# A change to a kernel

A Trainium2 kernel in raw Bass. Each change is traced through the code before it is run; then its result is given, and at the end why.

## The inputs

From the reference program:

~~~python
kernel_name = 'mk_conv_seq_d2_conv_nchw512_101b3e'
~~~

The reference program's inputs, by name, type and shape:

~~~text
x: float32 [8, 512, 32, 32]
L0_conv_gn_w: float32 [512]
L0_conv_gn_b: float32 [512]
L0_conv_qkv_w: float32 [1536, 512]
L0_conv_qkv_b: float32 [1536]
L0_conv_proj_w: float32 [512, 512]
L0_conv_proj_b: float32 [512]
L1_conv_wq: float32 [512, 512]
L1_conv_wk: float32 [512, 512]
L1_conv_wv: float32 [512, 512]
L1_conv_wo: float32 [512, 512]
L1_conv_ln_w: float32 [512]
L1_conv_ln_b: float32 [512]
~~~

## The kernel

This version passes the check below. Parts that the changes do not touch are left out, as marked.

~~~python
from contextlib import ExitStack
from dataclasses import dataclass
import numpy as np
import concourse.bass as bass
from concourse import mybir
ALU = mybir.AluOpType
ACT = mybir.ActivationFunctionType
F32 = mybir.dt.float32
F32R = mybir.dt.float32r
AX_X = mybir.AxisListType.X
P = 128
HALF = 512
BATCH, C, N = 8, 512, 1024
CT = C // P
NT = N // P
HEADS, HD = 8, 64
PAIRS = HEADS // 2
GROUP = C // 32
GN_EPS = 1e-5
ATT_SCALE = HD ** -0.5
class Count:
    def __init__(self, keys, step=1):
        self.value = {k: (n + 1) * step for n, k in enumerate(keys)}
        assert len(self.value) == len(keys)
    def __call__(self, key):
        return self.value[key]
ALL_HEADS, ALL_PAIRS = BATCH * HEADS, BATCH * PAIRS
STEPS = NT
TILES = ALL_HEADS * STEPS
# ... lines 30 to 50 stand in the diff
        if kind == 0 and g > 0:
            o = [("o", b0 - 1, t, i) for t in range(CT) for i in range(2)]
            for s in range(7):
                put(b, 1 + s, o[s])
            put(a + 2, 0, o[7])
# ... lines 56 to 73 stand in the diff
def piece_index(piece):
    return "vqko".index(piece[0]) * PAIRS + piece[-1] % PAIRS
PIECES = list(dict.fromkeys(piece_of(u) for u in UNIT_ORDER if u[0] in "vkqo" and u[0] != "vt"))
W_SLOTS = 2
FRESH = [m for m, piece in enumerate(PIECES) if piece_index(piece) not in map(piece_index, PIECES[:m])]
EARLY = 5
V_ORDER = [u for u in UNIT_ORDER if u[0] == "v"]
V_BEFORE = {u: w[1:] for w, u in zip(V_ORDER, V_ORDER[1:])}
def last_unit(piece):
    return (*piece, 1)
AHEAD = 3
def max_tile(h, s):
    if s < AHEAD:
        return h, NT - AHEAD + s
    return (h + 1, s - AHEAD) if h + 1 < ALL_HEADS else None
def before(h, s):
    return (h, s - 1) if s else (h - 1, STEPS - 1)
BANKS = 3
READ_BEHIND = dict(m=12, k=18, q=18, v=12, vt=18, o=14, g=10)
FREE_STEPS = {(h, s) for h in range(ALL_HEADS) for s in range(STEPS) if max_tile(h, s) and (h, s) not in PARTS}
POOL_PAIR = (1, 2)
def bank_events():
    at, begin, end = 0, {}, {}
    def take(e, columns):
        nonlocal at
        begin.setdefault(e, at)
        at += columns
        end[e] = at
    for u in PROLOGUE:
        take(u, 12)
    for h in range(ALL_HEADS):
        for s in range(STEPS):
            at += 6
            if (h, s) in FREE_STEPS:
                take(("m", *max_tile(h, s)), 2)
            else:
                at += 2
            for u, parts in PARTS.get((h, s), []):
                take(u, {"g": 1, "vt": 2}.get(u[0], 12 * len(parts) // len(UNIT_PARTS)))
            at += 4
    for u in EPILOGUE:
        take(u, 12)
    return begin, end
def assign_banks():
    begin, end = bank_events()
    lives = [[] for _ in range(BANKS)]
    for e in begin:
        if e[0] == "m":
            for i in POOL_PAIR:
                lives[i].append(e)
    def read(e):
        return end[e] + READ_BEHIND[e[0]]
    def clash(e, w):
        if begin[e] < end[w] and begin[w] < end[e]:
            return 1000
        return max(0, min(read(e), read(w)) - max(begin[e], begin[w]))
    bank, had = {}, {}
    for e in begin:
        if e[0] != "m":
            near = [[w for w in lives[i] if abs(begin[w] - begin[e]) < 100] for i in range(BANKS)]
            i = min(range(BANKS), key=lambda i: (sum(clash(e, w) for w in near[i]), i not in POOL_PAIR,
                                                 max([read(w) for w in near[i] if begin[w] < begin[e]], default=0)))
            bank[e] = i
            lives[i].append(e)
    for e in begin:
        where = POOL_PAIR if e[0] == "m" else (bank[e],)
        had[e] = [max((w for w in lives[i] if begin[w] < begin[e]), key=begin.get, default=None) for i in where]
    return bank, had
BANK, HAD_BANK = assign_banks()
def q_slot(h):
    return h % 3
def k_slot(h):
    return h % 4
@dataclass
class FirstLayer:
    ctx: ExitStack
    programs: dict
    shared: dict
    signals: dict
FIRST = []
def attention_layer(nc, x, w_pieces, bias_half, bias_v, bias_o, gn_wb, x1, consts):
    ident, gmat, s_const = consts
    ctx, places = ExitStack(), ExitStack()
    def sb(name, shape, dt=F32):
        return places.enter_context(nc.sbuf_tensor(name, shape, dt))
    def sem(name):
        return ctx.enter_context(nc.semaphore(name))
    wh = sb("w_high", [P, W_SLOTS, CT * P], F32R)
    wl = sb("w_low", [P, W_SLOTS, CT * P], F32R)
    xs = sb("x_tiles", [P, CT, N])
    hh = sb("h_high", [P, CT, N], F32R)
    hl = sb("h_low", [P, CT, N], F32R)
    k1 = sb("k_high_low", [P, 4, N], F32R)
    k2 = sb("k_high_one", [P, 4, N], F32R)
    q1 = sb("q_high_high", [P, 3, N], F32R)
    q2 = sb("q_low_max", [P, 3, N], F32R)
    v1 = sb("v_high", [P, 2, NT, 3, HD], F32R)
    v2 = sb("v_low", [P, 2, NT, 3, HD], F32R)
    ph = sb("p_high", [P, 2, N], F32R)
    pl = sb("p_low", [P, 2, N], F32R)
    p_full = sb("p_full", [P, 2, N])
    nd = sb("num_den", [P, 2, N])
    on = sb("o_normed", [P, N])
    oh = sb("o_high", [P, PAIRS, N], F32R)
    ol = sb("o_low", [P, PAIRS, N], F32R)
    v32 = sb("v_full", [P, HALF])
    sb("spare_small", [P, 2, 2, NT])
    mtop = sb("row_max_top", [P, 2, NT], F32R)
    bh = sb("bias_qk", [HD, 3 * HEADS])
    par = sb("columns", [P, 4, CT])
    bv, bo, gn_w, gn_b = (par[:, i, :] for i in range(4))
    bst = sb("bn_parts", [P, 2, 6])
    mv = sb("mean_var", [P, CT, 2])
    carry = sb("carry", [P, 1])
    gs = sb("gn_small", [P, 9, CT])
    dcol = sb("den_columns", [P, 2, NT])
    rcol = sb("rec_columns", [P, 2, NT])
    rrow = nc.dram_tensor("rec_rows", [2, N], F32).ap()
    w_split = nc.dram_tensor("w_split", [4 * PAIRS, 2, P, CT * P], F32).ap()
    tiles = ctx.enter_context(nc.psum_tensor("tiles", [P, 4, N], F32))
    ring, pv = tiles[:, 0:2, :], tiles[:, 2, HALF:N]
    banks = [tiles[:, 2, 0:HALF], tiles[:, 3, 0:HALF], tiles[:, 3, HALF:N]]
    raw2 = xs[:, :, :].rearrange("p c n -> p (c n)").rearrange("p (w m o) -> p w m o", w=2, m=CT)
    wv_p, wo_p = (t[:, :, :].rearrange("p c n -> p (c n)").rearrange("p (a m o) -> p a m o", a=2, m=CT)
                  for t in (hh, hl))
    s_unit, s_sc, s_max, s_phu, s_plu = (sem(n) for n in ("s_unit", "s_sc", "s_max", "s_phu", "s_plu"))
    s_ph, s_p32, s_kqh, s_v32, s_vh, s_nd, s_oh, s_hh, s_rawh = (
        sem(n) for n in ("s_ph", "s_p32", "s_kqh", "s_v32", "s_vh", "s_nd", "s_oh", "s_hh", "s_rawh"))
    s_mrow = [sem(f"s_mrow{i}") for i in range(2)]
# ... lines 203 to 209 stand in the diff
    s_raw2, s_raw2h, s_raw2l = sem("s_prod_raw"), sem("s_prod_high"), sem("s_prod_low")
    s_w = [sem(f"s_w{i}") for i in range(W_SLOTS)]
    s_twin = {(kind, i): sem(f"s_twin_{kind}{i}") for kind in "kq" for i in range(2)}
    s_dcol, s_rrow, s_rb = ([sem(f"{n}{a}") for a in range(2)] for n in ("s_dcol", "s_rrow", "s_rb"))
    s_xin = [sem(f"s_xin{i}") for i in range(CT)]
    s_xout = [sem(f"s_xout{i}") for i in range(CT)]
    s_par = sem("s_par")
    unit = Count(UNIT_ORDER)
    kq = Count([u for u in UNIT_ORDER if u[0] in ("k", "q")])
    vv = Count([u for u in UNIT_ORDER if u[0] == "v"])
    vt = Count([u for u in UNIT_ORDER if u[0] == "vt"])
    oo = Count([u for u in UNIT_ORDER if u[0] == "o"])
    bn2 = Count([(b, t, i) for b in range(BATCH) for t in range(CT) for i in range(2)])
    bt = Count([(b, t) for b in range(BATCH) for t in range(CT)])
    gst = Count([(b, w) for b in range(BATCH) for w in ("dev", "mean", "sq", "esum", "var", "ws", "bs")])
    in_turn = []
    for b in range(BATCH):
        in_turn += ([("r", b - 2)] if b > 1 else []) + [("x", b)]
    xin = Count(in_turn + [("r", BATCH - 2), ("r", BATCH - 1)], 16)
    xout = Count(list(range(BATCH)), 16)
    def fill_of(u):
        return banks[BANK[u]]
    def maxima(h, i):
        return h * NT + i + 1
    def max_place(h, s):
        return tiles[:, 3, :] if (h, s) in FREE_STEPS else ring[:, (h * STEPS + s + 1) % 2, :]
    h32 = Count([(0, 0)] + [(b, t) for b in range(1, BATCH) for t in range(CT)])
    def place(w):
        if w < W_SLOTS:
            return on[:, w * HALF:(w + 1) * HALF], wh[:, w, :], wl[:, w, :]
        if w < EARLY:
            a, cols = (w - W_SLOTS) // 2, slice((w % 2) * HALF, (w % 2 + 1) * HALF)
            return nd[:, a, cols], ph[:, a, cols], pl[:, a, cols]
        i = (w - EARLY) % 2
        return (xs[:, 2 * i, 0:HALF], xs[:, 2 * i, HALF:N].bitcast(F32R), xs[:, 2 * i + 1, 0:HALF].bitcast(F32R))
    def place_use(w):
        return (w, 1) if w < EARLY else (EARLY + (w - EARLY) % 2, (w - EARLY) // 2 + 1)
    def tensor(pe, then):
        mm = nc.tensor.matmul
        def fill_free(u):
            for w in HAD_BANK[u]:
                if w is not None:
                    bank_read(w)
        def bank_read(w):
            if w[0] == "m":
                pe.wait_ge(s_mx, maxima(*w[1:]))
            elif w[0] == "g":
                pe.wait_ge(s_gst, gst((w[1], "mean" if w[2] == 0 else "var")))
            elif w[0] == "v":
                pe.wait_ge(s_v32, vv(w))
            elif w[0] == "vt":
                pe.wait_ge(s_vl, vt(w))
            elif w[0] == "o":
                pe.wait_ge(s_x1, oo(w))
# ... lines 264 to 269 stand in the diff
            slot = m % W_SLOTS
            high, low = (oh, ol) if u[0] == "o" else (hh, hl)
            if 0 in parts:
                if m < W_SLOTS:
                    pe.wait_ge(s_rawh, m + 1)
                    pe.wait_ge(s_rawl, m + 1)
                else:
                    pe.wait_ge(s_w[slot], 32 * (m // W_SLOTS))
                if u[0] == "o":
                    pe.wait_ge(s_ol, PAIRS * (u[1] + 1))
# ... lines 280 to 286 stand in the diff
                w1, w2 = wh[:, slot, c * P:(c + 1) * P], wl[:, slot, c * P:(c + 1) * P]
# ... lines 288 to 294 stand in the diff
            fill_free(u)
            pe.wait_ge(s_v32, vv(("v", u[1], u[2])))
            for j in range(NT // 2):
                last = nc.tensor.transpose(fill[:, j * P:(j + 1) * P], v32[:, j * P:(j + 1) * P], ident[:, :])
            last.then_inc(s_unit, 1)
        def group_sums(u):
            fill = fill_of(u)
            fill_free(u)
            if u[2] == 0:
                pe.wait_ge(s_mv, bt((u[1], CT - 1)))
                src = mv[:, :, 0]
            else:
                pe.wait_ge(s_gst, gst((u[1], "esum")))
                src = gs[:, 3, :]
            mm(fill[:, 0:CT], gmat[:, :], src, start=True, stop=True).then_inc(s_unit, 1)
        def unit_work(u, parts=UNIT_PARTS):
            if u[0] == "g":
                group_sums(u)
            elif u[0] == "vt":
                turn_v(u)
            else:
                project(u, parts)
        def max_products(h, i, out):
            first = (i // 4) * HALF + i % 4
            for n in range(2):
                last = mm(out[:, n * HALF:(n + 1) * HALF], q1[:, q_slot(h), first:first + HALF - 3:4],
                          k1[:, k_slot(h), n * HALF:(n + 1) * HALF], start=True, stop=True)
            last.then_inc(s_max, 1)
        def take_first_max(i):
            if i % 4 == 0:
                pe.wait_ge(s_kqh, kq(("q", 0, i // 4)))
                pe.wait_ge(s_twin["q", i // 4], 32)
                pe.wait_ge(s_kql, kq(("k", 0, 1)))
            if i > 1:
                pe.wait_ge(s_mx, i - 1)
            max_products(0, i, ring[:, i % 2, :])
        def take_max(h, i, at):
            g = h // 2
            if h % 2 == 0 and i == 0:
                pe.wait_ge(s_kql, kq(("k", g, 1)))
            if h % 2 == 0 and i % 4 == 0:
                pe.wait_ge(s_kqh, kq(("q", g, i // 4)))
                pe.wait_ge(s_twin["q", i // 4], 32 * (g + 1))
            t = at[0] * STEPS + at[1]
            if at in FREE_STEPS:
                fill_free(("m", h, i))
            elif t > 0:
# ... lines 342 to 344 left out
            max_products(h, i, max_place(*at))
        def scores(h, s):
            t, wk, wq = h * STEPS + s, k_slot(h), q_slot(h)
# ... lines 348 to 361 left out
            for n in range(2):
                mm(out[:, n * HALF:(n + 1) * HALF], k1[:, wk, keys[n]], q1[:, wq, queries], start=True, stop=False)
            if s % 4 == 0:
                pe.wait_ge(s_mrow[s // 4], 16 * (h + 1))
            for n in range(2):
                last = mm(out[:, n * HALF:(n + 1) * HALF], k2[0:HD + 1, wk, keys[n]], q2[0:HD + 1, wq, queries],
                          start=False, stop=True)
            last.then_inc(s_sc, 1)
        def weights_of(v, t, n):
            h, j = t // STEPS, 2 * (t % 4) + n
            return v[:, (h // 2) % 2, j, h % 2:h % 2 + 2, :].rearrange("p a d -> p (a d)")
        def weigh_high(t):
            if t % 4 == 0 and t > 0:
                pe.wait_ge(s_nd, t // 4)
            if t % (2 * STEPS) == 0:
                pe.wait_ge(s_vl, vt(("vt", t // (2 * STEPS), 1)))
            pe.wait_ge(s_ph, t + 1)
            for n in range(2):
                p = ph[:, t % 2, n * HALF:(n + 1) * HALF]
                mm(pv[:, :], weights_of(v1, t, n), p, start=(t % 4 == 0 and n == 0), stop=False)
                last = mm(pv[:, :], weights_of(v2, t, n), p, start=False, stop=False)
            last.then_inc(s_phu, 1)
        def weigh_low(t):
            pe.wait_ge(s_pl, t + 1)
            for n in range(2):
                last = mm(pv[:, :], weights_of(v1, t, n), pl[:, t % 2, n * HALF:(n + 1) * HALF],
                          start=False, stop=(t % 4 == 3 and n == 1))
            last.then_inc(s_plu, 1)
        def step(h, s):
            t = h * STEPS + s
# ... lines 392 to 397 left out
            for u, parts in PARTS.get((h, s), []):
                unit_work(u, parts)
# ... lines 400 to 410 left out
        for h in range(ALL_HEADS):
            for s in range(STEPS):
                step(h, s)
# ... lines 414 to 416 left out
        def last_output(t, out):
# ... lines 418 to 420 left out
            pe.wait_ge(s_ol, ALL_PAIRS)
            pe.wait_ge(s_oh, ALL_PAIRS)
            for i in range(2):
                cols = slice(i * HALF, (i + 1) * HALF)
                for c in range(CT):
# ... lines 426 to 428 left out
                    last = mm(out[:, cols], w2, oh[:, c, cols], start=False, stop=(c == CT - 1))
                last.then_inc(s_unit, 1)
        then(pe, last_output)
    def scalar(act, then):
# ... lines 433 to 441 left out
            act.wait_ge(s_sc, t + 1)
            if t > 1:
                act.wait_ge(s_phu, t - 1)
            nc.scalar.activation(ph[:, r, :], ring[:, r, :], ACT.Exp, scale=ATT_SCALE).then_inc(s_ph, 1)
            if t > 1:
                act.wait_ge(s_pl, t - 1)
            nc.scalar.activation(p_full[:, r, :], ring[:, r, :], ACT.Exp, scale=ATT_SCALE).then_inc(s_p32, 1)
        def product_high(n):
            to, m = (wv_p, wo_p)[n // CT], n % CT
            if n == 0:
                act.wait_ge(s_unit, unit(last_unit(("v", ALL_PAIRS - 1))))
            act.wait_ge(s_raw2, 16 * (n // CT + 1))
            nc.scalar.activation(to[:, 0, m, :], raw2[:, n // CT, m, :], ACT.Copy).then_inc(s_raw2h, 1)
        def numer_denom(t):
            h, i = t // STEPS, (t % STEPS) // 4
            act.wait_ge(s_plu, t + 1)
            if i == 0 and h > 1:
                act.wait_ge(s_on, h - 1)
            nc.scalar.activation(nd[:, h % 2, i * HALF:(i + 1) * HALF], pv[:, :], ACT.Copy).then_inc(s_nd, 1)
        def kq_high(u):
            kind, n, i = u
            fill = fill_of(u)
            act.wait_ge(s_unit, unit(u))
            cols = slice(i * HALF, (i + 1) * HALF)
            for a in range(2):
                h = 2 * n + a
                if kind == "q" and h > 2:
                    act.wait_ge(s_sc, (h - 3) * STEPS + 4 * (i + 1))
                bias = (HEADS if kind == "k" else 0) + h % HEADS
                to = q1[0:HD, q_slot(h), cols] if kind == "q" else k1[0:HD, k_slot(h), cols]
                last = nc.scalar.activation(to, fill[a * HD:(a + 1) * HD, :], ACT.Identity,
                                            bias=bh[:, bias:bias + 1])
            last.then_inc(s_kqh, 1)
        def v_full(u):
            p = u[1] % PAIRS
            act.wait_ge(s_unit, unit(u))
            if vv(u) > 1:
                act.wait_ge(s_unit, unit(("vt", *V_BEFORE[u])))
            nc.scalar.activation(v32[:, :], fill_of(u)[:, :], ACT.Identity, bias=bv[:, p:p + 1]).then_inc(s_v32, 1)
        def v_high(u):
            n, i = u[1], u[2]
            act.wait_ge(s_unit, unit(u))
            nc.scalar.activation(v1[:, n % 2, 4 * i:4 * i + 4, 0:3:2, :],
                                 fill_of(u)[:, :].rearrange("p (j a d) -> p j a d", j=4, a=2),
                                 ACT.Copy).then_inc(s_vh, 1)
        def normed_full(b, t):
            act.wait_ge(s_gab, b + 1)
# ... lines 489 to 495 stand in the diff
            else:
                act.wait_ge(s_h32, h32((b, t)))
            nc.scalar.activation(hh[:, t, :], xs[:, t, :], ACT.Copy).then_inc(s_hh, 1)
        def o_high(g):
            act.wait_ge(s_on, 2 * g + 2)
            nc.scalar.activation(oh[:, g % PAIRS, :], on[:, :], ACT.Copy).then_inc(s_oh, 1)
        def unit_high(u):
            if u[0] in ("k", "q"):
                kq_high(u)
            elif u[0] == "v":
                v_full(u)
            elif u[0] == "vt":
                v_high(u)
        def step(h, s):
            t = h * STEPS + s
            if t % 4 == 1 and t > 1:
                numer_denom(t - 2)
            exps(t)
# ... lines 514 to 525 stand in the diff
                split_high(t + EARLY)
            if h == ALL_HEADS - 2:
                product_high(s)
        for w in range(EARLY):
            split_high(w)
        act.wait_ge(s_par, 16 * 4)
        normed_full(0, 0)
        for t in range(CT):
            normed_high(0, t)
        for u in PROLOGUE:
            unit_high(u)
        for w in range(W_SLOTS, EARLY):
            act.wait_ge(s_split[w], 32)
        for h in range(ALL_HEADS):
            for s in range(STEPS):
                step(h, s)
        numer_denom(TILES - 1)
        then(act, lambda: o_high(ALL_PAIRS - 1))
    def vector(dve, then):
        stt, tt = nc.vector.scalar_tensor_tensor, nc.vector.tensor_tensor
        def split_low(w):
            raw, high, low = place(w)
            dve.wait_ge(s_rawh, w + 1)
            tt(low, raw, high.bitcast(F32), ALU.subtract).then_inc(s_rawl, 1)
        def reduce_first_max(i):
            dve.wait_ge(s_max, i + 1)
            nc.vector.reduce_max(mtop[:, 0, i:i + 1], ring[:, i % 2, :], AX_X).then_inc(s_mx, 1)
        def normed_first(t):
            nc.vector.tensor_scalar(xs[:, t, :], xs[:, t, :], gs[:, 6, t:t + 1], gs[:, 7, t:t + 1], ALU.mult,
                                    ALU.add).then_inc(s_f32, 1)
        def reduce_max(h, i, at):
            dve.wait_ge(s_max, maxima(h, i))
            if h > 1:
                dve.wait_ge(s_mrow[i // 4], 16 * (h - 1))
            nc.vector.reduce_max(mtop[:, h % 2, i:i + 1], max_place(*at), AX_X).then_inc(s_mx, 1)
        def p_low(t):
            r = t % 2
            dve.wait_ge(s_p32, t + 1)
            if t > 1:
                dve.wait_ge(s_plu, t - 1)
            tt(pl[:, r, :], p_full[:, r, :], ph[:, r, :].bitcast(F32), ALU.subtract).then_inc(s_pl, 1)
        def kq_low(u):
            kind, n, i = u
            fill = fill_of(u)
            dve.wait_ge(s_kqh, kq(u))
            cols = slice(i * HALF, (i + 1) * HALF)
            for a in range(2):
                h = 2 * n + a
                bias = (HEADS if kind == "k" else 0) + h % HEADS
                w = q_slot(h) if kind == "q" else k_slot(h)
                to = q2[0:HD] if kind == "q" else k1[HD:P]
                high = q1[0:HD] if kind == "q" else k1[0:HD]
                last = stt(out=to[:, w, cols], in0=fill[a * HD:(a + 1) * HD, :],
                           scalar=bh[:, bias:bias + 1], in1=high[:, w, cols].bitcast(F32),
                           op0=ALU.add, op1=ALU.subtract)
            last.then_inc(s_kql, 1)
        def v_low(u):
            n, i = u[1], u[2]
            dve.wait_ge(s_vh, vt(u))
            js = slice(4 * i, 4 * i + 4)
            tt(v2[:, n % 2, js, 0:3:2, :], fill_of(u)[:, :].rearrange("p (j a d) -> p j a d", j=4, a=2),
               v1[:, n % 2, js, 0:3:2, :].bitcast(F32), ALU.subtract).then_inc(s_vl, 1)
# ... lines 588 to 616 left out
            nc.vector.tensor_scalar(gs[:, 4, :], fill[:, 0:CT], GN_EPS, None, ALU.add).then_inc(s_gst, 1)
        def group_scale(b):
            dve.wait_ge(s_rstd, b + 1)
            tt(gs[:, 6, :], gs[:, 5, :], gn_w, ALU.mult).then_inc(s_gst, 1)
            dve.wait_ge(s_gst, gst((b, "ws")))
            tt(gs[:, 2, :], gs[:, 8, :], gs[:, 6, :], ALU.mult).then_inc(s_gst, 1)
            dve.wait_ge(s_gst, gst((b, "bs")))
            tt(gs[:, 7, :], gn_b, gs[:, 2, :], ALU.subtract).then_inc(s_gab, 1)
        def unit_low(u):
            if u[0] in ("k", "q"):
                kq_low(u)
            elif u[0] == "vt":
                v_low(u)
            elif u[0] == "o":
                residual(u)
            elif u[0] == "g" and u[2] == 0:
                group_deviation(u[1])
            elif u[0] == "g":
                variance_out(u[1])
        def tile_stats(b, t):
            dve.wait_ge(s_xin[t], xin(("x", b)))
            if t > 0:
                dve.wait_ge(s_mv, bt((b, t - 1)))
            for i in range(2):
                nc.vector.bn_stats(bst[:, i, :], xs[:, t, i * HALF:(i + 1) * HALF]).then_inc(s_bn, 1)
            dve.wait_ge(s_bn, bn2((b, t, 1)))
            nc.vector.memset(carry[:, :], 0.0)
            nc.vector.bn_aggr(mv[:, t, :], bst[:, :, :].rearrange("p a s -> p (a s)")).then_inc(s_mv, 1)
        def normed_low(b, t):
            dve.wait_ge(s_hh, bt((b, t)))
            tt(hl[:, t, :], xs[:, t, :], hh[:, t, :].bitcast(F32), ALU.subtract).then_inc(s_hl, 1)
        def o_low(g):
            dve.wait_ge(s_on, 2 * g + 2)
            dve.wait_ge(s_oh, g + 1)
            tt(ol[:, g % PAIRS, :], on[:, :], oh[:, g % PAIRS, :].bitcast(F32), ALU.subtract).then_inc(s_ol, 1)
        def reciprocal(h):
            a = h % 2
            dve.wait_ge(s_dcol[a], 16 * (h // 2 + 1))
            nc.vector.reciprocal(rcol[:, a, :], dcol[:, a, :]).then_inc(s_rec, 1)
        def step(h, s):
            t = h * STEPS + s
            b = h // HEADS + 1
            block = max_tile(h, s)
            if t > 0:
                p_low(t - 1)
                for u in UNITS.get(before(h, s), []):
                    unit_low(u)
# ... lines 664 to 678 stand in the diff
            if t > 0 and t - 1 + EARLY < len(FRESH):
                split_low(t - 1 + EARLY)
            if t - 1 >= (ALL_HEADS - 2) * STEPS and t - 1 < (ALL_HEADS - 1) * STEPS:
                product_low((t - 1) % STEPS)
        nc.vector.memset(gs[:, 0, :], -0.5).then_inc(s_dset, 1)
        for t in range(CT):
            tile_stats(0, t)
        group_deviation(0)
        for w in range(W_SLOTS):
            split_low(w)
        variance_out(0)
        for w in range(W_SLOTS, EARLY):
            split_low(w)
        dve.wait_ge(s_par, 16 * 4)
        group_scale(0)
        dve.wait_ge(s_gab, 1)
        for t in range(1, CT):
            normed_first(t)
        for t in range(CT):
            normed_low(0, t)
        for u in PROLOGUE[2:6]:
            unit_low(u)
        for i in range(5):
            reduce_first_max(i)
        for u in PROLOGUE[6:]:
            unit_low(u)
        for w in range(W_SLOTS, EARLY):
            dve.wait_ge(s_split[w], 32)
        for h in range(ALL_HEADS):
            for s in range(STEPS):
                step(h, s)
        p_low(TILES - 1)
        reciprocal(ALL_HEADS - 1)
        then(dve, lambda: o_low(ALL_PAIRS - 1), last_residual)
    def gpsimd(pool, then):
        def normalise(h):
            a = h % 2
            rows = slice(a * HD, (a + 1) * HD)
# ... lines 717 to 728 stand in the diff
        nc.gpsimd.memset(v2[:, :, :, 1, :].bitcast(F32), 0.0).then_inc(s_pset, 1)
        pool.wait_ge(s_pset, 2)
        nc.gpsimd.memset(k2[HD:HD + 1, :, :].bitcast(F32), -1.0).then_inc(s_pset, 1)
        pool.wait_ge(s_pset, 3)
        pool.wait_ge(s_dset, 1)
# ... lines 734 to 740 stand in the diff
        then(pool)
    def sync(sp, early, then, raw4):
        def load_raw(w):
            i, use = place_use(w)
            if w >= EARLY:
                sp.wait_ge(s_hl, bt((0, CT - 1)))
            if use > 1:
                sp.wait_ge(s_rawl, w - 1)
            sp.dma_start(place(w)[0], w_pieces[piece_index(PIECES[FRESH[w]])]).then_inc(s_raw[i], 16)
        def store_split(w):
            _, high, low = place(w)
            to = w_split[piece_index(PIECES[FRESH[w]])]
            sp.wait_ge(s_rawl, w + 1)
            sp.dma_start(to[0], high.bitcast(F32)).then_inc(s_split[place_use(w)[0]], 16)
            sp.dma_start(to[1], low.bitcast(F32)).then_inc(s_split[place_use(w)[0]], 16)
        def load_piece(m):
            slot = m % W_SLOTS
            sp.wait_ge(s_unit, unit(last_unit(PIECES[m - W_SLOTS])))
            if m < 2 * W_SLOTS:
                sp.wait_ge(s_split[m - W_SLOTS], 32)
            if m in FRESH:
                i, use = place_use(FRESH.index(m))
                sp.wait_ge(s_split[i], 32 * use)
            src = w_split[piece_index(PIECES[m])]
            sp.dma_start(wh[:, slot, :].bitcast(F32), src[0]).then_inc(s_w[slot], 16)
            sp.dma_start(wl[:, slot, :].bitcast(F32), src[1]).then_inc(s_w[slot], 16)
        def twins(u):
            kind, n, i = u
            cols = slice(i * HALF, (i + 1) * HALF)
            sp.wait_ge(s_kqh, kq(u))
            for a in range(2):
                w = (q_slot if kind == "q" else k_slot)(2 * n + a)
                to, high = (q1[HD:P], q1[0:HD]) if kind == "q" else (k2[0:HD], k1[0:HD])
                sp.dma_start(to[:, w, cols].bitcast(F32), high[:, w, cols].bitcast(F32)).then_inc(s_twin[kind, i], 16)
        def max_to_row(h, i):
            sp.wait_ge(s_mx, maxima(h, 4 * i + 3))
            row = q2[HD:HD + 1, q_slot(h), i * HALF:(i + 1) * HALF].bitcast(F32)
            sp.dma_start(row.rearrange("o (p k) -> o p k", p=P), mtop[:, h % 2, 4 * i:4 * i + 4].bitcast(F32)
                         ).then_inc(s_mrow[i], 16)
        def den_to_columns(h):
            a = h % 2
            row = (1 - a) * HD
            sp.wait_ge(s_nd, 2 * h + 2)
            sp.dma_start(dcol[:, a, :], nd[row:row + 1, a, :].rearrange("o (p k) -> o p k", p=P)
                         ).then_inc(s_dcol[a], 16)
        def rec_to_row(h):
            a = h % 2
# ... lines 788 to 791 left out
        def rec_to_rows(h):
            a = h % 2
            sp.wait_ge(s_rrow[a], 16 * (h // 2 + 1))
            if h > 1:
                sp.wait_ge(s_ol, h // 2)
# ... lines 797 to 804 left out
        def load_residual(b, t):
            if b + 1 < BATCH:
                sp.wait_ge(s_hl, bt((b + 1, t)))
# ... lines 808 to 816 left out
        def step(h, s):
            here = UNITS.get((h, s), [])
            block = max_tile(h, s)
            t = h * STEPS + s
# ... lines 821 to 848 left out
            if h >= HEADS and h % HEADS == 2 and s == 2:
                store(h // HEADS - 1, CT - 1)
            if h >= HEADS and h % HEADS == 2 and s == 3:
                after_store(h // HEADS - 1, CT - 1)
# ... lines 853 to 859 left out
            if h % HEADS == 6 and s == 2 and h // HEADS + 1 < BATCH:
                for t in range(CT):
                    load_residual(h // HEADS, t)
# ... lines 863 to 880 left out
        for h in range(ALL_HEADS):
            for s in range(STEPS):
                step(h, s)
# ... lines 884 to 889 left out
    FIRST.append(FirstLayer(
        ctx, dict(tensor=tensor, scalar=scalar, vector=vector, gpsimd=gpsimd, sync=sync),
        dict(tiles=tiles, wv_p=wv_p, wo_p=wo_p),
        dict(s_sc=s_sc, s_p32=s_p32, s_pl=s_pl, s_plu=s_plu, s_mx=s_mx, s_nd=s_nd, s_kql=s_kql, s_vl=s_vl, s_ol=s_ol,
             s_oh=s_oh, s_on=s_on, s_x1=s_x1, s_unit=s_unit, s_mrow=s_mrow, s_raw2l=s_raw2l, s_raw2h=s_raw2h,
             stored=tokens_before, residual_done=lambda t: oo(("o", BATCH - 1, t, 1)),
             units_read=(kq(("q", ALL_PAIRS - 1, 1)), vt(("vt", ALL_PAIRS - 1, 1))),
             turned=unit(("vt", ALL_PAIRS - 1, 1)))))
# ... lines 898 to 910 left out
def round_order(i):
    t, a, b, c = batches_of(i)
    before = batch(i - 2)
# ... lines 914 to 919 left out
    elif i == 0:
        order = [("qt", b), ("kt", b), ("rows", t), ("xs", a), ("s", b), ("q", a), ("at", b), ("u", b)]
    elif i == 1:
        order = [("k", b), ("t", 0, t), ("qt", b), ("kt", b), ("t", 1, t), ("t", 2, t), ("t", 3, t),
                 ("x", 0, c), ("x", 1, c), ("id", a), ("x", 2, c), ("x", 3, c), ("s", b), ("rows", t), ("xs", a), ("e", 0, c),
                 ("e", 1, c), ("at", b), ("e", 2, c), ("u", b)]
    elif t is not None:
        order = [("q", b), ("t", 0, t), ("t", 1, t), ("id", a), ("k", b), ("t", 2, t), ("t", 3, t), ("e", 3, before),
                 ("qt", b), ("kt", b), ("x", 0, c), ("x", 1, c), ("rows", t), ("x", 2, c), ("x", 3, c), ("xs", a),
                 ("s", b), ("e", 0, c), ("e", 1, c), ("at", b), ("e", 2, c), ("u", b)]
    else:
        order = [("q", b), ("id", a), ("k", b), ("e", 3, before), ("qt", b), ("kt", b), ("x", 0, c), ("x", 1, c),
                 ("x", 2, c), ("x", 3, c), ("xs", a), ("s", b), ("e", 0, c), ("at", b), ("e", 1, c), ("u", b),
                 ("e", 2, c)]
    if i == BATCH:
        order.append(("e", 3, c))
    return [u for u in order if u[-1] is not None]
SPLIT1 = ("qt", "kt", "at", "xs")
UNITS1 = [u for i in ROUNDS for u in round_order(i)]
SLOTS1 = 4
TIME1 = dict(q=(5.4, 6), k=(5.4, 6), w=(5.4, 2.5), o=(5.4, 2), e=(5.4, 2.5), s=(2.9, 2), u=(2.6, 1.3), t=(0.9, 2.7), x=(0.9, 4),
             rows=(0.9, 32), id=(0.9, 6), qt=(0.9, 2.5), kt=(0.9, 2.5), xs=(0.9, 2.5), at=(0.4, 1.5))
HELD1 = {("rows", 0): 11, ("rows", 1): 19, ("o", 0, 0): 9, ("o", 1, 0): 4, ("o", 3, 0): 4, ("id", 1): 4}
def tile_slots():
    until, holder, slot, last, at, copied = [1, 2, 3, 0], [None] * SLOTS1, {}, {}, 0, 0
    for u in UNITS1:
        i = until.index(min(until))
        slot[u], last[u] = i, holder[i]
        at += TIME1[u[0]][0]
        free = at + HELD1.get(u, TIME1[u[0]][1])
        if u[0] == "t":
            copied = free = max(copied, at) + TIME1["t"][1]
        until[i], holder[i] = free, u
    return slot, last
SLOT1, HOLDER1 = tile_slots()
def top_layer(nc, x1, y, raw4, ln_wb, shapes_only, ident):
    first = FIRST.pop()
    mem, told = first.shared, first.signals
    with first.ctx as ctx:
        def sb(name, shape, dt=F32):
            return ctx.enter_context(nc.sbuf_tensor(name, shape, dt))
        def sem(name):
            return ctx.enter_context(nc.semaphore(name))
        def flat(ap):
            return ap.rearrange("p a b -> p (a b)")
        def whole(ap):
            return ap.rearrange("p a b c -> p (a b c)")
# ... lines 967 to 970 left out
        for i in range(2):
            x1_tiles.append(sb(f"x1_full{i}", [P, 2, N]))
            ww.append(sb(f"w_part{i}", [P, CT, C], F32R))
# ... lines 974 to 977 left out
        for i in range(2):
            back.append(sb(f"x_back{i}", [P, NT // 2, C]))
            xrow.append(sb(f"x_rows_part{i}", [P, RT, C], F32R))
        q_t, k_t = (sb(n, [P, 2, CT, TOP], F32R) for n in ("q_turned_parts", "k_turned_parts"))
        a_t = whole(q_t[:, :, :, :])[:, 0:2 * RT * TOP].rearrange("p (a j r) -> p a j r", a=2, j=RT)
# ... lines 983 to 985 left out
        raw_row = whole(qkn[:, :, :, :])
# ... lines 987 to 999 left out
        wq_row, wk_row = whole(wq[:, :, :, :]), whole(wk[:, :, :, :])
# ... lines 1001 to 1003 left out
        s_unit, s_load_w = sem("s_unit1"), sem("s_load_w")
        a_tok, a_sq, a_hi, a_ex, a_xh, a_row, a_z = (
            sem(n) for n in ("a_tok", "a_sq", "a_hi", "a_ex", "a_xh", "a_row", "a_z"))
        d_imp, d_cnt, d_sel, d_id, d_lo, d_ln, d_sm, d_set, d_row, d_y = (
            sem(n) for n in ("d_imp", "d_cnt", "d_sel", "d_id", "d_lo", "d_ln", "d_sm", "d_set", "d_row", "d_y"))
        p_pow, d_xl = sem("p_pow"), sem("d_xl")
        a_w, d_w, s_wr, a_wqk, p_wqk, s_lnb = (
            sem(n) for n in ("a_w", "d_w", "s_wr", "a_wqk", "p_wqk", "s_lnb"))
        s_gath = [sem(f"s_gath{r}") for r in range(RT)]
        s_scat = [sem(f"s_scat{r}") for r in range(RT)]
        s_tokd = [sem(f"s_tokd{i}") for i in range(2)]
        s_back = [sem(f"s_back{i}") for i in range(2)]
        s_in = [sem(f"s_x1in{c}") for c in range(CT)]
        s_again = [sem(f"s_again{i}") for i in range(2)]
        s_out = [sem(f"s_yout{i}") for i in range(2)]
# ... lines 1019 to 1023 left out
        ids = Count([(k, b) for b in ALL for k in (0, 1, "whole")])
        ln = Count([(w, k, b) for b in ALL for w in "qk"
                    for k in ("s0", "a0", "s1", "a1", "eps", "w0", "b0", "w1", "b1")])
# ... lines 1027 to 1030 left out
        def second_tensor(pe, last_output):
# ... lines 1032 to 1164 left out
            def change(u):
# ... lines 1166 to 1168 left out
                pe.wait_ge(d_lo, lo(("at", u[1])))
# ... lines 1170 to 1175 left out
            for i in ROUNDS:
                for u in round_order(i):
# ... lines 1178 to 1212 left out
                    elif kind == "at":
# ... lines 1214 to 1216 left out
        def second_scalar(act, last_o_high):
            act_ = nc.scalar.activation
            high_of = dict(xs=flat(xsp[:, 0, :, :]), qt=flat(q_t[:, 0, :, :]), kt=flat(k_t[:, 0, :, :]),
                           at=flat(a_t[:, 0, :, :]))
# ... lines 1221 to 1290 left out
        def second_vector(dve, last_o_low, last_residual):
            v = nc.vector
            part_of = dict(xs=[flat(xsp[:, i, :, :]) for i in range(2)],
                           qt=[flat(q_t[:, i, :, :]) for i in range(2)], kt=[flat(k_t[:, i, :, :]) for i in range(2)],
                           at=[flat(a_t[:, i, :, :]) for i in range(2)])
# ... lines 1296 to 1380 left out
            def softmax_in(b):
                src = slot(("s", b)).rearrange("p (r c) -> p r c", r=RT)[:, :, 0:TOP]
                step = lambda k: dve.wait_ge(d_sm, sf((k, b)))
                dve.wait_ge(s_unit, unit(("s", b)))
                v.tensor_scalar(ex[:, :, :], src, TOP_SCALE, None, ALU.mult).then_inc(d_sm, 1)
                step("scale")
                v.tensor_scalar(fin[:, :, :], ex[:, :, :], 0.0, 0.0, ALU.mult, ALU.is_equal).then_inc(d_sm, 1)
                v.memset(sc[:, :, :], 0.0).then_inc(d_sm, 1)
                step("zero")
                v.memset(carry[:, :], 0.0)
                v.copy_predicated(sc[:, :, :], fin[:, :, :], ex[:, :, :]).then_inc(d_sm, 1)
                step("guard")
                v.tensor_scalar(sc[:, :, :], sc[:, :, :], CLIP, -CLIP, ALU.min, ALU.max).then_inc(d_sm, 1)
                step("clip")
                v.reduce_max(sm[:, 3, :], sc[:, :, :], AX_X).then_inc(d_sm, 1)
                step("max")
                v.tensor_scalar(sm[:, 0, :], sm[:, 3, :], -1.0, None, ALU.mult).then_inc(d_sm, 1)
            def softmax_out(b):
                step = lambda k: dve.wait_ge(d_sm, sf((k, b)))
                dve.wait_ge(a_ex, RT * (b + 1))
                v.reciprocal(sm[:, 2, :], sm[:, 1, :]).then_inc(d_sm, 1)
                step("recip")
# ... lines 1403 to 1455 left out
            low(("at", 0))
# ... lines 1457 to 1479 left out
            low(("at", 1))
# ... lines 1481 to 1485 left out
            for i in ROUNDS[4:]:
# ... lines 1487 to 1516 left out
                if b is not None:
                    low(("at", b))
# ... lines 1519 to 1526 left out
        def second_gpsimd(pool):
# ... lines 1528 to 1530 left out
            def gather(b):
                pool.wait_ge(d_id, ids(("whole", b)))
# ... lines 1533 to 1537 left out
                else:
                    pool.wait_ge(told["s_oh"], ALL_PAIRS)
                    pool.wait_ge(told["s_ol"], ALL_PAIRS)
# ... lines 1541 to 1579 left out
        def load(sp, b):
            for c in range(CT):
                if b > 0:
                    sp.wait_ge(s_unit, unit(("t", CT - 1, b - 1)))
                else:
                    sp.wait_ge(told["s_sc"], (ALL_HEADS - 2) * STEPS)
# ... lines 1586 to 1592 left out
        def second_sync(sp, last_reciprocals, last_load, last_piece, last_store):
# ... lines 1594 to 1619 left out
            def load_weights(i):
                if i == 0:
                    sp.wait_ge(told["s_on"], ALL_HEADS)
# ... lines 1623 to 1695 left out
def make_constants(nc, ctx):
    ident = ctx.enter_context(nc.sbuf_tensor("identity", [P, P], F32))
# ... lines 1698 to 1721 left out
def kernel(**inputs):
    import concourse.bacc as bacc
    from concourse.bass_utils import run_bass_kernel_spmd
    a = {name: np.asarray(v) for name, v in inputs.items()}
# ... lines 1726 to 1728 left out
    arrays = dict(
# ... lines 1730 to 1732 left out
        bias_half=np.ascontiguousarray(qkv_b.reshape(3 * HEADS, HD).T),
# ... lines 1734 to 1743 left out
    ap = {name: nc.dram_tensor(f"in_{name}", v.shape, F32, kind="ExternalInput").ap() for name, v in arrays.items()}
# ... lines 1745 to 1751 left out
    r = run_bass_kernel_spmd(nc, [{f"in_{name}": v for name, v in arrays.items()}], core_ids=[0])
    return r.results[0]["out"].reshape(a["x"].shape)
~~~

## The check

Each version is built for the chip and then run in the instruction-level simulator with its race detector on. The run must end, and the outputs must be finite and agree with the reference within bounds. A version can fail by a data race, a semaphore race, a deadlock, NaN or inf, wrong values, a read of memory that it has not written, or a refusal by the build. The simulator fills memory that was never written with NaN and refuses most reads of bytes that still belong to an earlier tile.

## Change 1, to the kernel above

~~~diff
--- before.py
+++ after.py
@@ -30,21 +30,25 @@
 PROLOGUE = [("g", 0, 0), ("g", 0, 1), ("k", 0, 0), ("k", 0, 1), ("q", 0, 0), ("q", 0, 1), ("v", 0, 0), ("v", 0, 1),
             ("vt", 0, 0), ("vt", 0, 1)]
 EPILOGUE = [("o", BATCH - 1, t, i) for t in range(CT) for i in range(2)]
-UNIT_PARTS = (0, 1)
-def begins(k0, k1, q0, q1, v0, v1, vt0, vt1, whole=()):
-    begin = {("k", 0): k0, ("k", 1): k1, ("q", 0): q0, ("q", 1): q1, ("v", 0): v0, ("v", 1): v1}
-    return {**{u: (s, u in whole) for u, s in begin.items()}, ("vt", 0): vt0, ("vt", 1): vt1}
-PAIR_STEPS = (begins(0, 1, 6, 8, 2, 3, 3, 5, whole=(("k", 0), ("k", 1), ("v", 0), ("q", 1))),
-              begins(1, 3, 5, 8, 10, 12, 12, 14),
-              begins(0, 3, 6, 8, 10, 12, 12, 14),
-              begins(2, 4, 6, 8, 10, 12, 12, 14))
+UNIT_PARTS = tuple(range(CT))
+def whole(s):
+    return {s: UNIT_PARTS}
+def halves(s):
+    return {s: (0, 1), s + 1: (2, 3)}
+def by_tile(s):
+    return {s + c: (c,) for c in range(CT)}
+def begins(k0, k1, q0, q1, v0, v1, vt0, vt1):
+    return {("k", 0): k0, ("k", 1): k1, ("q", 0): q0, ("q", 1): q1, ("v", 0): v0, ("v", 1): v1,
+            ("vt", 0): {vt0: UNIT_PARTS}, ("vt", 1): {vt1: UNIT_PARTS}}
+PAIR_STEPS = (begins(whole(0), whole(1), halves(6), whole(8), whole(2), halves(3), 3, 5),
+              begins(halves(1), halves(3), halves(5), halves(8), halves(10), halves(12), 12, 14),
+              begins(halves(0), halves(2), halves(5), halves(7), by_tile(9), by_tile(9), 13, 15),
+              begins({-3: (0,), -2: (1,), -1: (2, 3)}, {-2: (0,), 0: (1, 2, 3)}, halves(4), halves(7),
+                     halves(10), halves(12), 12, 14))
 def parts_by_step():
     at = {}
     def put(h, s, u, parts=UNIT_PARTS):
         at.setdefault((h, s), []).append((u, parts))
-    def spread(h, s, u):
-        put(h, s, u, (0,))
-        put(h + (s + 1) // STEPS, (s + 1) % STEPS, u, (1,))
     for g in range(ALL_PAIRS):
         a, b, n, b0 = 2 * g, 2 * g + 1, g + 1, g // PAIRS
         kind = g % PAIRS
@@ -56,18 +60,15 @@
         if n == ALL_PAIRS:
             continue
         begin = PAIR_STEPS[kind]
-        for name, i in (("k", 0), ("k", 1), ("q", 0), ("q", 1), ("v", 0), ("v", 1)):
-            at_step, whole = begin[name, i]
-            (put if whole else spread)(a + at_step // STEPS, at_step % STEPS, (name, n, i))
-        for i in range(2):
-            at_step = begin["vt", i]
-            put(a + at_step // STEPS, at_step % STEPS, ("vt", n, i))
+        for (name, i), steps in begin.items():
+            for step, parts in steps.items():
+                put(a + step // STEPS, step % STEPS, (name, n, i), parts)
         if kind == 2 and b0 + 1 < BATCH:
             put(a, 0, ("g", b0 + 1, 0))
-            put(a, 3, ("g", b0 + 1, 1))
+            put(a, 2, ("g", b0 + 1, 1))
     return at
 PARTS = parts_by_step()
-UNITS = {at: [u for u, parts in us if 1 in parts] for at, us in PARTS.items()}
+UNITS = {at: [u for u, parts in us if UNIT_PARTS[-1] in parts] for at, us in PARTS.items()}
 UNIT_ORDER = PROLOGUE + [u for h in range(ALL_HEADS) for s in range(STEPS) for u in UNITS.get((h, s), [])] + EPILOGUE
 def piece_of(u):
     return ("o", u[1], u[2]) if u[0] == "o" else (u[0], u[1])
@@ -203,7 +204,7 @@
     s_pl, s_mx, s_kql, s_vl, s_x1, s_rec, s_bn, s_mv, s_gst, s_gab, s_h32, s_dset, s_rawl = (
         sem(n) for n in ("s_pl", "s_mx", "s_kql", "s_vl", "s_x1", "s_rec", "s_bn", "s_mv", "s_gst", "s_gab",
                          "s_h32", "s_dset", "s_rawl"))
-    s_on, s_ol, s_hl, s_rstd = (sem(n) for n in ("s_on", "s_ol", "s_hl", "s_rstd"))
+    s_on, s_ol, s_hl, s_hfree, s_rstd = (sem(n) for n in ("s_on", "s_ol", "s_hl", "s_hfree", "s_rstd"))
     s_raw = [sem(f"s_raw{i}") for i in range(EARLY + 2)]
     s_split = [sem(f"s_split{i}") for i in range(EARLY + 2)]
     s_pset, s_f32 = sem("s_pset"), sem("s_f32")
@@ -264,6 +265,7 @@
             else:
                 pe.wait_ge(s_kql, kq(w))
         def project(u, parts):
+            frees = u[0] == "v" and u[2] == 1 and u[1] % PAIRS == PAIRS - 1 and u[1] + 1 < ALL_PAIRS
             i = u[-1]
             fill = fill_of(u)
             m = PIECES.index(piece_of(u))
@@ -280,7 +282,7 @@
                     pe.wait_ge(s_oh, PAIRS * (u[1] + 1))
                 fill_free(u)
             cols = slice(i * HALF, (i + 1) * HALF)
-            for c in [2 * part + j for part in parts for j in range(2)]:
+            for c in parts:
                 if u[0] == "k" and u[1] % PAIRS == 0 and i == 0:
                     pe.wait_ge(s_hl, bt((u[1] // PAIRS, c)))
                     pe.wait_ge(s_hh, bt((u[1] // PAIRS, c)))
@@ -288,7 +290,9 @@
                 mm(fill[:, :], w1, high[:, c, cols], start=(c == 0), stop=False)
                 mm(fill[:, :], w1, low[:, c, cols], start=False, stop=False)
                 last = mm(fill[:, :], w2, high[:, c, cols], start=False, stop=(c == CT - 1))
-            if 1 in parts:
+                if frees and c < CT - 1:
+                    last.then_inc(s_hfree, 1)
+            if UNIT_PARTS[-1] in parts:
                 last.then_inc(s_unit, 1)
         def turn_v(u):
             fill = fill_of(u)
@@ -489,7 +493,9 @@
             a, c = gs[:, 6, t:t + 1], gs[:, 7, t:t + 1]
             nc.scalar.activation(xs[:, t, :], xs[:, t, :], ACT.Identity, bias=c, scale=a).then_inc(s_h32, 1)
         def normed_high(b, t):
-            if b > 0 and t >= 1:
+            if b > 0 and t < CT - 1:
+                act.wait_ge(s_hfree, (CT - 1) * (b - 1) + t + 1)
+            elif b > 0:
                 act.wait_ge(s_unit, unit(("v", PAIRS * b - 1, 1)))
             if b == 0 and t > 0:
                 act.wait_ge(s_f32, t)
@@ -514,12 +520,12 @@
             for u in UNITS.get((h, s), []):
                 unit_high(u)
             b = h // HEADS + 1
-            if h % HEADS == 5 and b < BATCH and 1 <= s <= 4:
-                normed_full(b, s - 1)
-            if h % HEADS == 5 and b < BATCH and s >= 5:
-                normed_high(b, s - 5)
-            if h % HEADS == 6 and b < BATCH and s == 0:
-                normed_high(b, CT - 1)
+            if h % HEADS == 4 and b < BATCH and s >= 6:
+                normed_full(b, s - 6)
+            if h % HEADS == 5 and b < BATCH and s < 2:
+                normed_full(b, s + 2)
+            if h % HEADS == 5 and b < BATCH and 2 <= s < 6:
+                normed_high(b, s - 2)
             if h % 2 == 0 and h > 0 and s == 7:
                 o_high(h // 2 - 1)
             if t + EARLY < len(FRESH):
@@ -664,15 +670,13 @@
             if b < BATCH:
                 if h % HEADS == 3 and s in (1, 3, 4, 5):
                     tile_stats(b, (1, 3, 4, 5).index(s))
-                if h % HEADS == 5 and s >= 6:
-                    normed_low(b, s - 6)
-                if h % HEADS == 6 and s < 2:
-                    normed_low(b, s + 2)
+                if h % HEADS == 5 and 3 <= s < 7:
+                    normed_low(b, s - 3)
             if h % 2 == 1 and h > 1 and s == 0:
                 o_low(h // 2 - 1)
             if block:
                 reduce_max(*block, (h, s))
-            if b < BATCH and h % HEADS == 5 and s == 0:
+            if b < BATCH and h % HEADS == 4 and s == 5:
                 group_scale(b)
             if h > 0 and s == 3:
                 reciprocal(h - 1)
@@ -717,12 +721,12 @@
             pool.wait_ge(s_rb[a], 16 * (h // 2 + 1))
             pool.wait_ge(s_nd, 2 * h + 2)
             if a == 1:
-                pool.wait_ge(s_rstd, min((h + 3) // HEADS + 1, BATCH))
+                pool.wait_ge(s_rstd, min((h + 5) // HEADS + 1, BATCH))
             nc.gpsimd.tensor_tensor(on[rows, :], nd[rows, a, :], on[rows, :], ALU.mult).then_inc(s_on, 1)
         def rstd(b):
             pool.wait_ge(s_gst, gst((b, "var")))
             if b > 0:
-                pool.wait_ge(s_on, HEADS * (b - 1) + 4)
+                pool.wait_ge(s_on, HEADS * (b - 1) + 3)
             nc.gpsimd.tensor_tensor(gs[:, 5, :], gs[:, 4, :], gs[:, 0, :], ALU.pow).then_inc(s_rstd, 1)
         nc.gpsimd.memset(v1[:, :, :, 1, :].bitcast(F32), 1.0).then_inc(s_pset, 1)
         pool.wait_ge(s_pset, 1)
@@ -734,7 +738,7 @@
         rstd(0)
         for h in range(1, ALL_HEADS):
             b = h // HEADS + 1
-            if h % HEADS == 5 and b < BATCH:
+            if h % HEADS == 4 and b < BATCH:
                 rstd(b)
             normalise(h - 1)
         normalise(ALL_HEADS - 1)
~~~

### Trace

1. Hunks in order.
 - Units now have four parts, one per contraction tile `c`. `PAIR_STEPS` maps each unit to steps, negative ones included. `g` unit 1 moves from step 3 to step 2.
 - `s_hfree` is a new semaphore.
 - `project` loops `for c in parts`, and the last `v` unit of a batch increments `s_hfree` after c = 0, 1, 2.
 - `normed_high` waits on `s_hfree` for t < 3.
 - ScalarE: `normed_full` moves to (4,6), (4,7), (5,0), (5,1), and `normed_high` to (5,2)..(5,5) (heads mod 8).
 - VectorE: `normed_low` moves to (5,3)..(5,6), and `group_scale` to (4,5).
 - GpSimd: `rstd` moves to h%8==4, with new `s_on` and `s_rstd` thresholds.

2. Schedule by hand for kind 2 (g=2, a=4, n=3).
 - k0 is at (4,0),(4,1), k1 at (4,2),(4,3), q0 at (4,5),(4,6), q1 at (4,7),(5,0).
 - v0 and v1 place tile c at (5,1+c). vt0 is at (5,5), vt1 at (5,7).
 - Kind 3 (g=3, a=6, n=4): `-3//8 = -1` and `-3%8 = 5`. So k0 has c0 at (5,5), c1 at (5,6), c2,3 at (5,7), and k1 has c0 at (5,6), c1..3 at (6,0).
 - Each unit's part 3 occurs once, so `UNITS` and every `Count` name each unit once. `o` units use the default of all four parts.

3. Are hh and hl overwritten under a reader?
 - `normed_high(1,0)` waits for `s_hfree` >= 3*0+0+1 = 1. That increment sits on v(3,1)'s third matmul of c=0.
 - v(3,0) c=0 is put before v(3,1) c=0 in the same step, and q(3,1) ended at (5,0). The Trainium skill's TensorE page says matmuls start and complete in program order, so all old readers of tile 0 are finished.
 - t=2 needs 3, made at c=2. t=3 needs v(3,1)'s `s_unit`. For b=2 the first threshold is 4, the first increment of pair 7. The last freeing pair is 27, for b=7; pair 31 is excluded and nobody waits for it.
 - hl is written only after `dve.wait_ge(s_hh, bt((b, t)))`, so it inherits the order.

4. Does PE read new h too early? k(4,0) waits `s_hl` and `s_hh` per tile. k(4,1) has no wait, but its c0 at (5,6) follows k(4,0) c0 at (5,5), and its c1..3 at (6,0) follow (5,7). Covered by queue order behind the waits.

5. k slots: `k_slot(8)=0` and `k_slot(9)=1` are the slots of heads 4 and 5.
 - `kq_high` has an `s_sc` wait only for q, and k(4,0) now completes in step (5,7), while head 5 is current. Can its writes hit `k1` before scores(5,7) reads it?
 - The body of `step` before the units is left out. `bank_events` counts 6 columns, then the maximum's 2, then the units, then 4.
 - `scores` is 4 matmuls, `weigh_low` 2 and `weigh_high` 4. The leading 6 fit scores plus the low product, with the high product trailing.
 - ScalarE agrees: `numer_denom(t-2)` at step t needs the low product of t-2, and `exps(t)` needs the high product of t-2.
 - Under that order scores(5,7) precedes the k unit on PE, and `s_unit` implies it completed. Head 5's own maxima ended at (5,2). k(4,1) completes at (6,0), later still.

6. Weight slots.
 - Pieces never overlap: q(3) ends (5,0), v(3) occupies (5,1)..(5,4), k(4) starts (5,5).
 - `load_piece(k4)` waits for q(3)'s last unit, already past. q(4) starts at (6,4), after k(4,1) ends at (6,0). No PE wait on a load that itself waits for later PE work.

7. Single `v32` buffer, with v0 and v1 both finishing at (5,4).
 - ScalarE's `v_full(v1)` waits `unit(("vt", 3, 0))`, which PE issues at (5,5). Is there a cycle?
 - Let T=(5,5). PE needs ring halves freed by `exps` up to T-1, which precedes `unit_high` in ScalarE's step. It also needs `reduce_max` of (5,4), where VectorE waits only for tile 1 of hh, made at (5,3).
 - `weigh_high` of (5,4) needs `s_nd` from ScalarE's step (5,5). It falls in the trailing 4, after vt0.
 - VectorE at (5,5) does `p_low` before waiting for tile 2, so the low product is not held either.

8. The other half of that cycle is vt0's bank. If vt0 took v1's bank, `fill_free` would wait for `v_full(v1)`, which waits for vt0.
 - Columns: v1 ends, then 4+6+2, so vt0 begins at end+12, and `read(v1)` = end+12: clash 0.
 - The tie prefers banks 1 and 2, then the smallest latest read. v1 has the latest read of all, 3 above v0's, so the other pool bank wins. If that holds v0, the wait is `vv(v0)`, already satisfied. No cycle.

9. Other banks.
 - k0 begins 14 columns after v1 ends, past its read estimate. k1 overlaps k0 and pays 1000 to share, so it takes another bank. vt1 at (5,7) overlaps both and takes the third.
 - v0 spans about 60 columns, within the 100-column window.
 - k1 has no part at -1, but k0 does, so (5,7) is not a free step and no maximum lands in an open accumulation.

10. q writes.
 - Kind 3 q0 completes at (6,5): for head 9, `s_sc` >= 6*8+4 = 52, made by (6,3). q1 completes at (7,0) and needs 56, made by (6,7).
 - Maxima for head 8 start at (7,3), and their second half at (7,7), so q is ready.

11. GroupNorm.
 - Statistics end at VectorE (3,5), g0 is at (4,0), its reader at (4,1), g1 at (4,2), variance at VectorE (4,3), `rstd` at h=4, `group_scale` at (4,5), `normed_full` from (4,6).
 - `rstd(1)` waits `s_on` 3: normalise 0, 1, 2 come before it in the loop. normalise(3) waits (3+5)//8+1 = 2 on `s_rstd`, made just before it. normalise(1) asks 1, and h=59 or later is capped at 8.
 - No consumer of `s_on` 4 stands before (4,3): `o_high(1)` is at (4,7), `o_low(1)` at (5,0).

12. xs. `normed_full(b,3)` at (5,1) precedes `normed_high(b,3)` at (5,5), which waits `s_h32`. `load_residual` stays at (6,2) behind `s_hl`, now produced earlier. The in-place writes follow `s_gab`, hence the statistics.

13. Last batch. `product_high` at head 62 waits for v(31,1), done at (61,4). One extra semaphore is a small growth; the exact total cannot be formed.

14. Weighing. The riskiest new access is the k(4,0) write into head 5's slot, closed by scores(5,7) preceding the unit on PE, as the 6/units/4 column model implies. Next is the v32 wait across a step, closed by the bank tie-break. Both rest partly on the unseen step body. No printed line yields a fault, so the forecast is that the version should pass.

Verdict before the run: it passes the check (chance of passing: 83 in 100).

### Result

The version deadlocked.

~~~text
DeadlockException: Deadlock detected!
simulate(): machine quiescent with 6 timeline(s) still parked — deadlock:
  Core 0: ACT waits for PE, PE waits for ACT.
  Core 0: ACT is stuck at I-20312 (Activation, kernel.py:484): s_unit (Sem101) is 326 and must be >= 327. PE I-13167 (Matmult, kernel.py:302) would add 1, but comes 4 instructions after I-13163, where PE is stuck; 9 more instructions would add to it.
  Core 0: PE is stuck at I-13163 (EventSemaphore, just before kernel.py:302): s_v32 (Sem109) is 63 and must be >= 64. ACT I-20312 (Activation, kernel.py:484) would add 1, but ACT is stuck at it.
  Core 0: PL is stuck at I-26757 (EventSemaphore, just before kernel.py:725): s_rb1 (Sem165) is 480 and must be >= 496. SP I-28765 (DMACopy, kernel.py:801) would add 16, but comes 16 instructions after I-28740, where SP is stuck; 1 more instruction would add to it.
  Core 0: DVE is stuck at I-25182 (EventSemaphore, just before kernel.py:572): s_p32 (Sem107) is 493 and must be >= 494. ACT I-20320 (Activation, kernel.py:452) would add 1, but comes 5 instructions after I-20312, where ACT is stuck; 18 more instructions would add to it.
  Core 0: SP is stuck at I-28740 (DMACopy, kernel.py:782): s_mx (Sem118) is 499 and must be >= 500. DVE I-25188 (TensorReduce, kernel.py:566) would add 1, but comes 4 instructions after I-25182, where DVE is stuck; 12 more instructions would add to it.
~~~

## Trying a fix

ACT, in `v_full` of v(31,1), needs `s_unit` 327 from vt(31,0). PE, in vt(31,0), needs `s_v32` 64, v(31,1)'s own count: `fill_free` found v(31,1) in its bank. Counting columns from step (60,4), v0 is [92,149) in bank 1, v1 [95,152) in bank 0, because q1 in bank 2 is read until 98. vt0 is [164,166), read until 184. Pair 32 does not exist, so (61,6) is free and its maximum, [176,178), costs both pool banks 8; v1's estimate ends at 164, so bank 0 costs 0. Earlier batches have k0 at that step. The `by_tile` pair, ending both v units before vt0, set it off. A repair must forbid that bank in `clash`, for every `V_BEFORE` pair; a column estimate cannot express this cycle.

~~~diff
--- before.py
+++ after.py
@@ -127,4 +127,6 @@
     def clash(e, w):
         if begin[e] < end[w] and begin[w] < end[e]:
+            return 1000
+        if e[0] == "vt" and V_BEFORE.get(w) == e[1:]:
             return 1000
         return max(0, min(read(e), read(w)) - max(begin[e], begin[w]))
~~~

vt(31,0) now takes bank 2, last used by q1, so PE can turn v0 and release ACT. Only a bank that would form this cycle costs more, so choices that already avoided it stay. The new risk is the maximum at (61,6), which must wait for `v_low` of vt0; VectorE reaches that before its `reduce_max` of the step and needs only earlier scores and products. The hidden step bodies and the untested second layer remain. Chance of passing: 86 in 100.

The patched version passed the check.

The pass confirms that excluding this bank frees both queues; the patched version was not run on a chip. The patch cures the fault and keeps the four-part schedule whole. By the columns, `vt0` of pair 31 moves to bank 2, so the maximum of (61,6) now also has to wait for its `v_low`, an estimated clash of 8 columns. The pass does not show the bank chosen. The try's "A repair must forbid that bank in `clash`" was too strong. Steps in `PAIR_STEPS` that let `vt0` start before v1 ends would make their columns overlap, and `clash` would then already charge 1000, as before the change; a second `v32` buffer would remove the other wait. Neither was run.

## Why change 1 failed

The rule that decides is in the code: ACT and PE each run their queue in order, and each waited for an increment that the other can make only once its own wait has passed, so a chip would hang too. One wait comes from the single `v32` buffer, through `V_BEFORE`; the other comes from `fill_free`, through the bank choice.

Before the change v1 of a kind 2 pair was spread over steps 12 and 13, with `vt0` at step 12. The two overlapped in columns, so `clash` already gave 1000 for their sharing a bank.

The trace in hindsight. Step 8 went wrong. It named the right danger, "if vt0 took v1's bank", then closed it with "The tie prefers banks 1 and 2". It priced `vt0` only against v0 and v1 and assumed a tie. `assign_banks` puts every "m" tile into banks 1 and 2 before any unit is placed, later ones included. The reasoning was also done for g=2 only, where k(4,0) at (5,6) keeps that step from being free.

Step 9 repeats that limit: "k0 does" have a part at (5,7) only while a next pair exists. Its conclusion survives, since `vt1` stands at (5,7) and at (61,7) as well; it did not look at (61,6). Step 13 visited the last batch, but among its bank choices checked none.

Running `if n == ALL_PAIRS: continue` for g=31 shows (61,6) without parts, hence in `FREE_STEPS` with `max_tile` (62,3), and the tie is gone. Step 7 listed the PE and ACT waits correctly but relied on step 8. Step 14 ranked this wait second and called it closed; its "No printed line yields a fault" is false, since `assign_banks` and the waits of both queues are printed.

To carry over. When a schedule change lets a unit start after its neighbour's accumulation has ended, recompute the bank choice for the last group too, with all preplaced tiles priced in. Then check that the bank's previous holder is not released by an instruction that waits, directly or through other queues, for this very unit.
